# A change to a kernel

A Trainium2 kernel in raw Bass. Each change is traced through the code before it is run; then its result is given, and at the end why.

## The inputs

From the reference program:

~~~python
kernel_name = 'mk_gnn_preln_d4_gnn_r64_111ab1'
~~~

The reference program's inputs, by name, type and shape:

~~~text
x: float32 [100000, 64]
src: int32 [50000]
dst: int32 [50000]
edge_type_16: int32 [50000]
L0_gnn_weight: float32 [16, 64, 64]
L1_gnn_Wl: float32 [3, 64, 64]
L1_gnn_Wr: float32 [3, 64, 64]
L1_gnn_b: float32 [3, 64]
L2_gnn_weight1: float32 [64, 64]
L2_gnn_weight2: float32 [64, 64]
L3_gnn_Wl1: float32 [128, 64]
L3_gnn_bl1: float32 [128]
L3_gnn_Wr1: float32 [128, 64]
L3_gnn_br1: float32 [128]
L3_gnn_att1: float32 [4, 32]
L3_gnn_bias1: float32 [128]
L3_gnn_Wl2: float32 [64, 128]
L3_gnn_bl2: float32 [64]
L3_gnn_Wr2: float32 [64, 128]
L3_gnn_br2: float32 [64]
L3_gnn_att2: float32 [1, 64]
L3_gnn_bias2: float32 [64]
~~~

## The kernel

This version passes the check below. Parts that the changes do not touch are left out, as marked.

~~~python
from contextlib import ExitStack
import numpy as np
import concourse.bass as bass
from concourse import mybir
ALU = mybir.AluOpType
ACT = mybir.ActivationFunctionType
F32 = mybir.dt.float32
F16 = mybir.dt.float16
I32 = mybir.dt.int32
AX_X = mybir.AxisListType.X
P = 128
N = 100000
# ... lines 13 to 21 left out
GROUPS = C // G4
# ... lines 23 to 57 left out
def build_program(nc, x, src, dst, etype, w0, wl, wr, wb, w1, w2, gwl1, gbl1, gwr1, gbr1, gatt1, gbias1,
                  gwl2, gbl2, gwr2, gbr2, gatt2, gbias2, out):
    with ExitStack() as ctx:
# ... lines 61 to 94 left out
        G = sb("G", [P, 2, C * D])
# ... lines 96 to 100 left out
        AT = sb("AT", [P, 2, 512])
        SX = sb("SX", [P, 2, 1024])
        XC = sb("XC", [P, C * D])
# ... lines 104 to 178 left out
        s_turned, s_copied = sem("groups_transposed"), sem("transposed_copied")
# ... lines 180 to 186 left out
        s_exp, s_elu = sem("exponentials_made"), sem("elu_made")
# ... lines 188 to 211 left out
        ALL = GROUPS * CHUNKS
        def edge_units(v):
            made = [("step0", v), ("back2", v - 3)], [("step1", v - 1), ("sum", v - 1), ("back1", v - 2)], [("step2", v - 2), ("back0", v - 1)]
            return [[(stage, u) for stage, u in part if 0 <= u < ALL] for part in made]
        EDGE_UNITS = [unit for v in range(ALL + 3) for part in edge_units(v) for unit in part]
# ... lines 217 to 248 left out
        IN_LAYERS = Nodes([t[0:NP_, 0:NW] for t in upper] + [spare[0:NP_, j * NW:(j + 1) * NW] for j in range(3)],
                          [SX[0:NP_, j, :] for j in range(2)],
# ... lines 251 to 253 left out
        IN_ATT2 = Nodes([flat[0][0:NP_, j * NW:(j + 1) * NW] for j in range(7)],
# ... lines 255 to 257 left out
                        [[SX[:, k, 0:NW4] for k in range(2)], [SX[:, k, 512:512 + NW4] for k in range(2)],
# ... lines 259 to 264 left out
        def node_units(v, first=EARLY_GROUPS, end=NGROUPS):
            made = [("turn", v), ("step0", v - 1), ("step1", v - 2), ("step2", v - 3), ("back", v - 4)]
            return [(stage, first + w) for stage, w in made if 0 <= w < end - first]
# ... lines 268 to 285 left out
        FEATS_AT_ONCE = 8
# ... lines 287 to 293 left out
        HOT_P = [SX[:].bitcast(F16)[:, b, 0:HOT_COLS * P].rearrange("p (j n) -> p j n", n=P) for b in range(2)]
# ... lines 295 to 297 left out
        MASKED = [SX[:].rearrange("p b n -> p (b n)"), EE[:, 6:, :].rearrange("p k t -> p (k t)")[:, 0:2048]]
        counts, before = {}, {}
# ... lines 300 to 305 left out
        for k, layer in enumerate(LAYERS):
            normed = k >= 2
            plan(layer, ld=TURNS * 16, res=normed * TURNS * 16, st=(1 + normed) * TURNS * 16, tot=TURNS * 16, gath=TURNS * 16 * G4,
                 scan=CHUNKS, ready=GROUPS * CHUNKS + 1, group=GROUPS * CHUNKS + 1, done=(CHUNKS + 2) * normed, ln=normed, carry=1,
                 patch=(2 + normed) * 16, patched=(1 + normed) * 16)
        plan("att1", ld=TURNS * 16, st=TURNS * 16, gath=TURNS * 16 * G4, ready=CHUNKS, group=GROUPS * CHUNKS, patch=16)
        plan("sum1", ld=TURNS * 16, st=TURNS * 16, scan=C * CHUNKS, ready=2 * ALL + 1, group=GROUPS * CHUNKS + 1, carry=1,
             patch=16, patched=32)
        plan("att2", ld=TURNS * 16, done=CHUNKS, patch=16)
        plan("sum2", ld=2 * TURNS * 16, st=TURNS * 16, ready=ALL, carry=1, patch=32, patched=16)
# ... lines 316 to 319 left out
        for name in ("att1", "soft1", "sum1", "sum1 patch", "att2", "soft2", "sum2", "sum2 patch"):
# ... lines 321 to 323 left out
        SUM_LAG = 2
# ... lines 325 to 329 left out
        ELU = [AT[:, 0, :], AT[:, 1, :], XC[:, 0:512], XC[:, 512:1024]]
        TURNED_IN = (0, 1, 4, 5)
# ... lines 332 to 353 left out
        def _(sp):
# ... lines 355 to 432 left out
            def products_out(phase):
                def wait(i, b):
                    sp.wait_ge(s_out, before[phase, "group"] + AHEAD + GROUPS * (i + 1))
# ... lines 436 to 454 left out
            def layer_program(k, layer):
# ... lines 456 to 467 left out
                def body(i, b, last_it, first=False, more=True):
# ... lines 469 to 473 left out
                    if more:
                        sp.wait_ge(s_copied, before[layer, "group"] + GROUPS * (i + 1))
                        right_in(i + 2, b)
                    if not normed:
                        sp.wait_ge(s_out, before[layer, "group"] + AHEAD + GROUPS * (i + 1))
# ... lines 479 to 538 left out
            def sums(i, it, b, more=True):
                sp.wait_ge(s_scan, before["sum1", "scan"] + C * (i + 1))
# ... lines 541 to 543 left out
                products_out("sum1")(i, b)
# ... lines 545 to 547 left out
            for b in range(2):
                sums(CHUNKS - 2 + b, TURNS - 1, b, more=False)
                sp.wait_ge(s_rows[b], 32 * (TURNS + 1))
                sp.wait_ge(s_st[b], before["sum1", "st"] + 16 * TURNS)
            barrier()
            patched("sum1", 2)
# ... lines 554 to 599 left out
        def _(pool):
# ... lines 601 to 644 left out
                    settle()
                    with pool.Fori(0, TURNS) as it:
                        for b in range(2):
                            step.reset()
                            w = 2 * it + b
                            step(pool.tensor_copy(w_record, record[:, bass.ds(w * (4 * C), 4 * C)]))
                            step(pool.tensor_copy(w_place, places[:, bass.ds(w * C, C)]))
                            for j in range(C):
                                pool.indirect_dma_start(sort_rows, bass.IndirectOffsetOnAxis(ap=w_place[:, j:j + 1], axis=0),
                                                        w_record[:, 4 * j:4 * j + 4], None, bounds_check=ROWS - 1,
                                                        oob_is_err=False).then_inc(s_place[b], 16)
                            pool.wait_ge(s_place[b], bit * (TURNS * 16 * C) + it * (16 * C) + 16 * C)
                            settle()
                    pool.dma_start(record, sort_rows.rearrange("(p t) k -> p (t k)", t=TILES)).then_inc(s_move, 16)
                    moved_in_pass(3)
                    pool.drain().then_inc(s_moved, 1)
                step.reset()
            pool.wait_ge(s_order, 1)
            def keep_rows(turn):
                b, to = turn % 2, (xsrc, xdst)[turn // PCHUNKS]
                pool.wait_ge(s_pg[b], 16 * PC * (turn // 2 + 1))
                pool.dma_start(chunk(to, turn % PCHUNKS, PC * D), PG[:, b, :]).then_inc(s_pst[b], 16)
            for turn in range(2 * PCHUNKS):
                b, idx = turn % 2, (srci, dsti)[turn // PCHUNKS]
                if turn >= 2:
                    pool.wait_ge(*kept_rows(turn - 2))
                for j in range(PC):
                    at = turn % PCHUNKS * PC + j
                    gather(PG[:, b, j * D:(j + 1) * D], x, idx[:, at:at + 1], N - 1, s_pg[b])
                    if j == PC // 2 and turn and turn - 1 not in SP_KEEPS:
                        keep_rows(turn - 1)
            keep_rows(2 * PCHUNKS - 1)
            for b in range(2):
                pool.wait_ge(*kept_rows(2 * PCHUNKS - 2 + b))
            pool.wait_ge(s_info, 16)
            def after(phase):
                pool.wait_ge(bar, 4 * BAR[phase])
            def scatter(of, table_, idx, bound, signal):
                return pool.indirect_dma_start(table_, bass.IndirectOffsetOnAxis(ap=idx, axis=0), of, None,
                                               bounds_check=bound, oob_is_err=False).then_inc(signal, 16)
            at_tail, to_tail, last_tail = colsi[:, IX_FTG:IX_FTG + 1], colsi[:, IX_FT:IX_FT + 1], colsi[:, IX_LAST:IX_LAST + 1]
            to_tail4, last_tail4 = colsi[:, IX_FT4:IX_FT4 + 1], colsi[:, IX_LAST4:IX_LAST4 + 1]
            pool.iota(EE[:, 3, :].bitcast(I32), pattern=[[1, TILES]], base=0, channel_multiplier=TILES).then_inc(s_rows_id, 1)
            gather(PG[:, 0, 0:2], node_info, colsi[:, IX_LASTQ:IX_LASTQ + 1], P * LOB * HI - 1, s_patch)
            for t in range(TILES):
                if t == TILES - 48:
                    after("prep")
                    gather(XB[:, 0, 0:D], by_row(resid[0]), at_tail, ROWS - 1, s_first)
                if t == TILES - 24:
                    pool.wait_ge(s_fnorm, 1)
                    scatter(O[:, 0, 0:D], states[0], to_tail, ROWS - 1, s_fput)
                    scatter(XB[:, 0, 0:D], by_row(resid[0]), to_tail, ROWS - 1, s_fput)
                gather(INFO[:, t, :], node_info, srcq[:, t:t + 1], P * LOB * HI - 1, s_infog if t < INFO_LEFT else s_info_left)
            pool.wait_ge(s_fput, 32)
            def gathers(phase, table_, idx, free):
                for i in range(CHUNKS):
                    b = i % 2
                    if i >= 2:
                        free(i, i // 2, b)
                    at = (i if phase in LAYERS else CHUNKS - 1 - i) * C
                    for j in range(C):
                        gather(G[:, b, j * D:(j + 1) * D], table_, idx[:, at + j:at + j + 1], table_.shape[0] - 1, s_g[b][j // G4])
            for k, layer in enumerate(LAYERS):
                normed = k >= 2
                after(layer)
                gathers(layer, states[k][0:2 * ROWS, :], srcq, lambda i, it, b: pool.wait_ge(s_scan, before[layer, "scan"] - 1 + i))
                after(layer + " patch")
                gather(R[:, 0, 0:D], by_row(total[k + 1]), at_tail, ROWS - 1, s_patch)
                gather(HH[:, 0, D:D2], states[k][0:2 * ROWS, :], at_tail, ROWS - 1, s_patch)
                if normed:
                    gather(XB[:, 0, 0:D], by_row(resid[k - 2]), at_tail, ROWS - 1, s_patch)
                    pool.wait_ge(s_done, before[layer, "done"] + CHUNKS + 2)
                else:
                    pool.wait_ge(s_out, before[layer, "group"] + AHEAD + GROUPS * CHUNKS + 1)
                if k < 3:
                    scatter(O[:, 0, 0:D], states[k + 1], to_tail, ROWS - 1, s_patched)
                else:
                    scatter(O[:, 0, 0:D], states[3], to_tail4, 3 * ROWS - 1, s_patched)
                if normed:
                    scatter(XB[:, 0, 0:D], by_row(resid[k - 1]), to_tail, ROWS - 1, s_patched)
# ... lines 725 to 730 stand in the diff
            scatter(O[:, 0, 0:D], states_l2, to_tail, ROWS - 1, s_patched)
            scatter(O[:, 0, C * D:C * D + D], by_row(table_r2), to_tail, ROWS - 1, s_patched)
            after("att2")
            gather(VB[:], by_row(table_r2), last_tail, ROWS - 1, s_patch)
            for i in range(CHUNKS):
                if i >= 4:
                    pool.wait_ge(s_kept_near[i % 4], 16 * (i // 4))
                at = (CHUNKS - 1 - i) * C
                for j in range(C):
                    gather(NEAR[i % 4][:, j * D:(j + 1) * D], states_l2, dsti[:, at + j:at + j + 1], ROWS, s_near[i % 4])
            after("sum2")
            for i in range(CHUNKS):
                b = i % 2
                for j in range(C):
                    if j % G4 == 0:
                        pool.wait_ge(s_ready, before["sum2", "ready"] + GROUPS * i + j // G4 + 1)
                    scatter(O[:, b, j * D:(j + 1) * D], out, dstq[:, i * C + j:i * C + j + 1], N - 1, s_sc[b])
            after("sum2 patch")
            gather(R[:, 0, 0:D], by_row(total_g2), at_tail, ROWS - 1, s_patch)
            gather(XB[:, 0, 0:D], by_row(resid[2]), at_tail, ROWS - 1, s_patch)
            pool.wait_ge(s_sm, SM_STEPS)
            scatter(O[:, 0, 0:D], out, colsi[:, IX_OUT:IX_OUT + 1], N - 1, s_patched)
            pool.wait_ge(s_patched, counts["patched"])
        @block.vector
        def _(dve):
            step = Chain(dve, chv)
            barrier = Barrier(dve)
            cast, tt, ts = dve.tensor_copy, dve.tensor_tensor, dve.tensor_scalar
            def col(k):
                return cols[:, k:k + 1]
            def coli(k):
                return colsi[:, k:k + 1]
            step(dve.memset(zeroh[:], 0.0))
            step(dve.memset(ones[:], 1.0))
            step(dve.memset(epsc[:], EPS))
            step(dve.memset(onec[:], 1.0))
            dve.wait_ge(s_const, 5)
            step(cast(iota_h[:], XC[:, 0:HI + 1].bitcast(I32)))
            step(cast(relc[:], XC[:, 0:RELS // 2].bitcast(I32)))
            step(ts(relc[0:D], relc[0:D], 2.0, None, ALU.mult))
            step(ts(relc[D:P], relc[D:P], 2.0, 1.0, ALU.mult, ALU.add))
            dve.wait_ge(s_dst, 16 * 3)
            step(cast(number, dsti[:]))
            step(dve.memset(few[:], -1.0))
            step(tt(one[:, 1:], number[:, 0:TILES - 1], number[:, 1:], ALU.is_gt))
            step(dve.memset(one[:, 0:1], 0.0))
            dve.tensor_reduce(few[:, 0:1], one, AX_X, ALU.max).then_inc(s_ends, 1)
            dve.wait_ge(s_met, 1)
            ends, out_of_order = all_sums[0:1, :], masked[0:1, :]
            step(cast(ends, PS[0:1, 7, 0:P]))
            step(dve.memset(out_of_order, 0.0))
            step(tt(out_of_order[:, 1:], ends[:, 0:P - 1], PS[0:1, 7, P + 1:2 * P], ALU.is_gt))
            step(tt(out_of_order, out_of_order, PS[0:1, 7, 2 * P:3 * P], ALU.max))
            step(dve.tensor_reduce(few[0:1, 2:3], out_of_order, AX_X, ALU.max))
            cast(few[0:1, 3:4].bitcast(I32), few[0:1, 2:3]).then_inc(s_asked, 1)
            dve.wait_ge(s_asked, SETUP_ASKS)
            disorder = dve.value_load(few[0:1, 3:4].bitcast(I32), min_val=0, max_val=1)
            step.reset()
            with dve.If(disorder > 0):
                dve.wait_ge(s_in, 16 * 6)
                dve.wait_ge(s_moved, 1)
                step(cast(number, as_int.bitcast(I32)))
                for k, of in enumerate((dsti[:], dsti[:], srci[:], tmp[:].bitcast(I32))):
                    step(cast(fields_of[:, k, :], of))
                step(dve.memset(place, 1.0))
                with dve.Fori(0, BITS) as bit:
                    step.reset()
                    key = fields_of[:, 0, :]
                    step(ts(as_int.bitcast(I32), key, 1, None, ALU.bitwise_and))
                    step(cast(one, as_int.bitcast(I32)))
                    step(ts(key, key, 1, None, ALU.logical_shift_right))
                    step(ts(as_int, one, -1.0, 1.0, ALU.mult, ALU.add))
                    step(dve.memset(place, 1.0))
                    step(dve.tensor_tensor_scan(out=zeros, data0=place, data1=as_int, initial=0.0, op0=ALU.mult, op1=ALU.add))
                    cast(few[:, 0:1], zeros[:, TILES - 1:TILES]).then_inc(s_asked, 1)
                    dve.wait_ge(s_moved, bit * PASS_ASKS + 2)
                    step(dve.memset(few[:, 6:7], 0.0))
                    step(dve.tensor_reduce(few[:, 1:2], all_sums, AX_X, ALU.add))
                    step(tt(masked, all_sums, before_me, ALU.mult))
                    step(dve.tensor_reduce(few[:, 2:3], masked, AX_X, ALU.add))
# ... lines 811 to 961 left out
            def scans(out_, in_, flags, initial, width, n=C, backward=False):
                order = slice(None, None, -1) if backward else slice(None)
# ... lines 964 to 967 left out
            def by_parts(out_, in0, in1, op, size=G4):
                n = out_.shape[1]
                for at in range(0, n, size):
                    some = slice(at, min(at + size, n))
                    last = tt(out_[:, some], in0[:, some], in1[:, some], op)
# ... lines 973 to 1081 left out
            def source_rows(some, part):
                tail_at, out_of_src = INFO[:, some, 0], INFO[:, some, 1]
                row, own, s_p, s_t, spare_, of_dst = tmp[:, some], EE[:, 3, some], SRC_P[:, some], SRC_T[:, some], EE[:, 10, some], EE[:, 2, some]
# ... lines 1085 to 1088 left out
                step(cast(srcq[:, some], row))
# ... lines 1090 to 1100 left out
                step(cast(srci[:, some], own))
                step(cast(of_dst, dsti[:, some]))
                step(ts(row, row, float(ROWS), None, ALU.min))
                step(cast(dsti[:, some], row))
                step(tt(of_dst, of_dst, tail[:, some], ALU.mult))
                step(dve.scalar_tensor_tensor(out=of_dst, in0=rest[:, some], scalar=FAR, in1=of_dst, op0=ALU.mult, op1=ALU.add))
                step(cast(dstq[:, some], of_dst))
                dve.wait_ge(s_deg_root, part + 1)
                step(dve.reciprocal(rs_src[:, some], rs_src[:, some]))
            dve.wait_ge(s_infog, 16 * INFO_LEFT)
            source_rows(slice(0, INFO_LEFT), 0)
            dve.wait_ge(s_info_left, 16 * (TILES - INFO_LEFT))
            source_rows(slice(INFO_LEFT, TILES), 1)
# ... lines 1114 to 1117 left out
            def operands(k, i, b, g):
                some = slice(g * G4, (g + 1) * G4)
                r, (left, right) = cut(R[:, b, 0:CD])[:, some], (half[:, some] for half in halves(b, C))
# ... lines 1121 to 1131 left out
            def new_states(k, layer, part, i, b, first, n):
                some, rows_ = slice(first, first + n), slice(first * D, (first + n) * D)
                total_, spread_, dev, inv, shift, diff = (t[:, some] for t in RLN)
                stats_ = RSTATS[:, some]
                at = RNORMS + (k - 2) * (CHUNKS + 1) + part
                dve.wait_ge(s_out, before[layer, "group"] + AHEAD + GROUPS * i + (first + n) // G4)
# ... lines 1138 to 1189 left out
            for k, layer in enumerate(LAYERS):
                normed = k >= 2
                def rows_of(i, it, b, between=None):
# ... lines 1193 to 1195 left out
                    for g in range(GROUPS):
                        dve.wait_ge(s_g[b][g], before[layer, "gath"] + 16 * G4 * (it + 1))
                        if k == 3:
                            some = cut(G[:, b, g * G4 * D:(g + 1) * G4 * D])
                            step(tt(some, some, over(rs_src[:, bass.ds(i * C + g * G4, G4)], D), ALU.mult))
# ... lines 1201 to 1262 left out
                if normed:
                    dve.wait_ge(s_out, before[layer, "group"] + AHEAD + GROUPS * CHUNKS + 1)
# ... lines 1265 to 1299 left out
                for h in range(heads):
                    step(dve.scalar_tensor_tensor(out=Z[:, h, :], in0=first_seg[:], scalar=tz[:, 6, h:h + 1], in1=Z[:, h, :], op0=ALU.mult, op1=ALU.add))
                if spread:
                    for h in range(heads):
                        step(dve.tensor_tensor_scan(out=Y[:, h, ::-1], data0=rest[:, ::-1], data1=Z[:, h, ::-1], initial=0.0, op0=ALU.mult, op1=ALU.max))
                    ts(tz[:, 7, 0:heads], Y[:, 0:heads, 0], col(FT_HAS), None, ALU.mult).then_inc(s_sm, 1)
                    dve.wait_ge(s_sm, at + 10)
                    step(cast(tz[:, 5, 0:heads], PS[:, 3, 0:heads]))
                    for h in range(heads):
                        step(dve.scalar_tensor_tensor(out=Y[:, h, :], in0=last_seg[:], scalar=tz[:, 5, h:h + 1], in1=Y[:, h, :], op0=ALU.mult, op1=ALU.max))
                    return
                step(ts(Z[:, 0:heads, :], Z[:, 0:heads, :], 1e-16, None, ALU.add))
                step(dve.reciprocal(Z[:, 0:heads, :], Z[:, 0:heads, :]))
                step(tt(Y[:, 0:heads, :], Z[:, 0:heads, :], first_tail[:].unsqueeze(1).broadcast_to([P, heads, TILES]), ALU.mult))
                step(dve.tensor_reduce(tz[:, 5, 0:heads], Y[:, 0:heads, :], AX_X, ALU.add))
            def back(i):
                return i * (-1) + (CHUNKS - 1)
            dve.wait_ge(s_patch, before["att1", "patch"] + 16)
            step(cast(HH[:, 1, D:D2], VB[:]))
            def spread(phase, i, it, b, to, initial):
                dve.wait_ge(s_ld[b], before[phase, "ld"] + 16 * (it + 1))
                at = bass.ds(back(i) * C, C)
                step(by_parts(cut(XB[:, b, :]), cut(XB[:, b, :]), over(tail[:, at], D), ALU.mult))
                step(cast(st[:, 0, :], rest[:, at]))
                return scans(to, cut(XB[:, b, :]), st[:, 0, :], initial, D, backward=True)
            def operands1(i, it, b):
                step.reset()
                spread("att1", i, it, b, halves(b, C)[1], HH[:, 1 - b, D:D2]).then_inc(s_ready, 1)
                dve.wait_ge(s_ready, before["att1", "ready"] + 1 + i)
                step(dve.memset(col(SCR), 0.0))
            def scores1(i, it, b):
                dve.wait_ge(s_st[b], before["att1", "st"] + 16 * it)
                step(dve.memset(col(SCR), 0.0))
                for g in range(GROUPS):
                    k = (g + b * GROUPS) % 2
                    at = before["att1", "group"] + GROUPS * i + g
                    dve.wait_ge(s_sums, GROUPS * i + g + 1)
                    dve.scalar_tensor_tensor(out=SX[:, k, 0:512], in0=SX[:, k, 0:512], scalar=0.2, in1=SX[:, k, 0:512],
                                             op0=ALU.mult, op1=ALU.max).then_inc(s_leaky, 1)
                    dve.wait_ge(s_mult, at + 1 + AHEAD)
                    tt(cut(O[:, b, g * 512:(g + 1) * 512], D2), cut(PS[:, 6 + k, :], D2), bl1b[:].unsqueeze(1).broadcast_to([P, G4, D2]),
                       ALU.add).then_inc(s_out, 1)
                dve.wait_ge(s_scored, GROUPS * i + GROUPS)
                step(cast(Ea[:, :, bass.ds(back(i) * C, C)].rearrange("p h j -> p j h"), cut(PS[:, 2 + b, 0:C * HEADS], HEADS)))
            operands1(0, 0, 0)
            with dve.Fori(0, TURNS - 1) as it:
                operands1(2 * it + 1, it, 1)
                scores1(2 * it, it, 0)
                operands1(2 * it + 2, it + 1, 0)
                scores1(2 * it + 1, it, 1)
            operands1(CHUNKS - 1, TURNS - 1, 1)
            scores1(CHUNKS - 2, TURNS - 1, 0)
            scores1(CHUNKS - 1, TURNS - 1, 1)
            step.reset()
            barrier()
            softmax(HEADS, Ea, Eb, Ec, 0, spread=True)
            barrier()
            def weights(i, k):
                some, z = Ea[:, :, i * C:(i + 1) * C], Eb[:, :, i * C:(i + 1) * C]
                if 3 * i + k:
                    dve.wait_ge(s_rscaled, ALPHAS_BEFORE + 3 * i + k)
                if k == 0:
                    made = ts(z, z, 1e-16, None, ALU.add)
                elif k == 1:
                    made = dve.reciprocal(z, z)
                else:
                    made = tt(some, some, z, ALU.mult)
                made.then_inc(s_rscaled, 1)
            def weigh(n, half):
                i, g = divmod(n, GROUPS)
                b, first = i % 2, g * G4 + half * (G4 // 2)
                if g == 0 and half == 0:
                    dve.wait_ge(s_rscaled, ALPHAS_BEFORE + 3 * (i + 1))
                    dve.wait_ge(s_ld[b], before["sum1", "ld"] + 16 * (i // 2 + 1))
                rows_ = head_rows(XL[b][:, first * D2:(first + G4 // 2) * D2])
                share = Ea[:, :, i * C + first:i * C + first + G4 // 2].rearrange("p h j -> p j h").unsqueeze(3).broadcast_to(
                    [P, G4 // 2, HEADS, D2 // HEADS])
                tt(rows_, rows_, share, ALU.mult).then_inc(s_ready, 1)
            def sum_row(n, q):
                i, g = divmod(n, GROUPS)
                b, j = i % 2, g * G4 + q
                if j == 0 and i >= 2:
                    dve.wait_ge(s_st[b], before["sum1", "st"] + 16 * (i // 2))
                if q % 2 == 0:
                    dve.wait_ge(s_ready, before["sum1", "ready"] + 2 * n + q // 2 + 1)
                if i + j:
                    dve.wait_ge(s_scan, before["sum1", "scan"] + i * C + j)
# ... lines 1387 to 1420 stand in the diff
                step(dve.memset(REST[k], 0.0))
            dve.nop().then_inc(s_rest, 1)
            step(cast(by_feature(HH[:, 0, 0:CD])[:, :, 0], VB[:]))
            def node_slot(at):
                for j in slots_at(at):
                    k = EARLY + j
                    if j >= 1 and k - 1 < NCHUNKS:
                        node_scale(k - 1)
                    if k < NCHUNKS:
                        node_stats(k)
                    if j >= NLAG:
                        node_add(k - NLAG)
            def scores2(i, b):
                step.reset()
                one, two = HH[:, 0, 0:CD], HH[:, 1, 0:CD]
                at = slice((CHUNKS - 1 - i) * C, (CHUNKS - i) * C)
                dve.wait_ge(s_ld[b], before["att2", "ld"] + 16 * (i // 2 + 1))
                turned = by_feature(XC[:])
                step(by_parts(turned, XB[:, b, :].rearrange("p (t f) -> p f t", f=D), tail[:, at].unsqueeze(1).broadcast_to([P, D, C]), ALU.mult, FEATS_AT_ONCE))
                step(dve.scalar_tensor_tensor(out=turned[:, :, C - 1], in0=by_feature(one)[:, :, 0], scalar=rest[:, at.stop - 1:at.stop],
                                              in1=turned[:, :, C - 1], op0=ALU.mult, op1=ALU.add))
                node_slot(4 * i)
                dve.wait_ge(s_rest, i + 2)
                flags = REST[i % 2].rearrange("p f t -> p (f t)")
                for f in range(0, CD, FEATS_AT_ONCE * C):
                    some = slice(f, f + FEATS_AT_ONCE * C)
                    last = dve.tensor_tensor_scan(out=one[:, some][:, ::-1], data0=flags[:, some][:, ::-1], data1=XC[:, some][:, ::-1], initial=0.0,
                                                  op0=ALU.mult, op1=ALU.add)
                last.then_inc(s_scan2, 1)
                node_slot(4 * i + 1)
                dve.wait_ge(s_near[i % 4], 16 * C * (i // 4 + 1))
                step(dve.memset(col(SCR), 0.0))
                dve.wait_ge(s_scan2, i + 1)
                step(by_parts(cut(two), cut(NEAR[i % 4]), one.rearrange("p (f t) -> p t f", t=C), ALU.add))
                for g in range(GROUPS):
                    some = two[:, g * G4 * D:(g + 1) * G4 * D]
                    last = dve.scalar_tensor_tensor(out=some, in0=some, scalar=0.2, in1=some, op0=ALU.mult, op1=ALU.max)
                step(last)
                node_slot(4 * i + 2)
                step(by_parts(cut(two), cut(two), attb2[:].unsqueeze(1).broadcast_to([P, C, D]), ALU.mult))
                dve.tensor_reduce(Eb[:, 0, at], cut(two), AX_X, ALU.add).then_inc(s_done, 1)
                node_slot(4 * i + 3)
            for i in range(CHUNKS):
                scores2(i, i % 2)
            step.reset()
            barrier()
            softmax(1, Eb, Ea, Ec, SM_SECOND)
            barrier()
            def result(r, o, xb, n, inverse):
                step(by_parts(cut(o), cut(r), inverse, ALU.mult))
                step(by_parts(cut(o), cut(o), bias2b[:].unsqueeze(1).broadcast_to([P, n, D]), ALU.add))
                return by_parts(cut(o), cut(o), cut(xb), ALU.add)
            def weighted2(i, it, b, first=False):
                step.reset()
                dve.wait_ge(s_ld[b], before["sum2", "ld"] + 32 * (it + 1))
                if not first:
                    dve.wait_ge(s_st[b], before["sum2", "st"] + 16 * it)
                    dve.wait_ge(s_sc[b], it * (16 * C))
                step(dve.memset(col(SCR), 0.0))
                for g in range(GROUPS):
                    rows_, at = slice(g * G4 * D, (g + 1) * G4 * D), bass.ds(i * C + g * G4, G4)
                    some = cut(G[:, b, rows_])
                    step(tt(some, some, over(Eb[:, 0, at], D), ALU.mult))
                    for j in range(g * G4, (g + 1) * G4):
                        row_before = R[:, b, (j - 1) * D:j * D] if j else R[:, 1 - b, CD - D:CD]
                        step(dve.scalar_tensor_tensor(out=R[:, b, j * D:(j + 1) * D], in0=row_before, scalar=same[:, bass.ds(i * C + j, 1)],
                                                      in1=G[:, b, j * D:(j + 1) * D], op0=ALU.mult, op1=ALU.add))
                    result(R[:, b, rows_], O[:, b, rows_], XB[:, b, rows_], G4, over(Ec[:, 0, at], D)).then_inc(s_ready, 1)
            for b in range(2):
                weighted2(b, 0, b, first=True)
            paired(dve, TURNS, weighted2, start=1)
            step.reset()
            barrier()
            dve.wait_ge(s_patch, before["sum2", "patch"] + 32)
            dve.wait_ge(s_carry, before["sum2", "carry"] + 1)
            step(tt(R[:, 0, 0:D], R[:, 0, 0:D], PS[:, 3, 0:D], ALU.add))
            result(R[:, 0, 0:D], O[:, 0, 0:D], XB[:, 0, 0:D], 1, over(tz[:, 5, 0:1], D)).then_inc(s_sm, 1)
            barrier()
        @block.tensor
        def _(pe):
# ... lines 1501 to 1591 left out
            for v in range(ALL + 3):
                if v + 1 < ALL:
# ... lines 1594 to 1597 left out
                if v < ALL:
# ... lines 1599 to 1601 left out
                if v < ALL:
# ... lines 1603 to 1612 left out
            def turn(phase, i, b, g, n=G4, freed=None):
                if phase in LAYERS or phase == "sum1":
# ... lines 1615 to 1619 left out
                if 2 <= g < GROUPS:
                    pe.wait_ge(*(freed(i, g - 2) if freed else (s_copied, before[phase, "group"] + GROUPS * i + g - 1)))
# ... lines 1622 to 1624 left out
                last.then_inc(s_turned, 1)
            def multiply(phase, i, b, g, weights, bias, width, n=G4, to_bank=None, ready=None):
                k = (g + b * GROUPS) % 2
                at = before[phase, "group"] + GROUPS * i + g
                if ready is None:
                    pe.wait_ge(s_copied, before[phase, "group"] + GROUPS * i + g + 1)
# ... lines 1631 to 1677 left out
            for k, layer in enumerate(LAYERS):
# ... lines 1679 to 1683 left out
                made = products(layer, *how, beside=early_nodes if k >= 2 else None)
                def counted(i, it, b):
# ... lines 1686 to 1690 left out
                    made(i, it, b)
# ... lines 1692 to 1695 left out
                else:
                    for i in range(CHUNKS):
                        made(i, i // 2, i % 2)
# ... lines 1699 to 1705 left out
            def sums1(i, b, g):
                k = (g + b * GROUPS) % 2
                at = before["att1", "group"] + GROUPS * i + g
# ... lines 1709 to 1715 left out
            def scored1(i, b, g):
                k = (g + b * GROUPS) % 2
                pe.wait_ge(s_leaky, GROUPS * i + g + 1)
                for q in range(G4):
                    at = (g * G4 + q) * HEADS
                    last = pe.matmul(PS[:, 2 + b, at:at + HEADS], SX[:, k, q * P:(q + 1) * P], ATTD[:], start=True, stop=True,
# ... lines 1722 to 1751 left out
            def turn1(n, rows_, width=G4):
                if n >= 4:
                    pe.wait_ge(s_exp, n - 3)
                for q in range(width):
                    last = pe.transpose(PS[:, TURNED_IN[n % 4], q * P:(q + 1) * P], rows_[:, q * D2:(q + 1) * D2], ident[:])
                last.then_inc(s_turned, 1)
            def multiply1(n, width=G4):
                k = n % 2
                pe.wait_ge(s_elu, n + 1 + AHEAD)
                pe.wait_ge(s_out, before["sum1", "group"] + n + 1)
                for q in range(width):
                    pe.matmul(PS[:, 6 + k, q * D2:(q + 1) * D2], ELU[n % 4][:, q * P:(q + 1) * P], WG2[:], start=q == 0, stop=False,
# ... lines 1764 to 1766 left out
            for n in range(ALL + 2):
                if n < ALL:
                    i, g = divmod(n, GROUPS)
                    pe.wait_ge(s_scan, before["sum1", "scan"] + G4 * (n + 1))
# ... lines 1771 to 1775 left out
            pe.wait_ge(s_ready, before["sum1", "ready"] + 2 * ALL + 1)
            turn1(ALL, HH[:, 0, 0:D2], 1)
            multiply1(ALL, 1)
# ... lines 1779 to 1789 left out
        def _(act):
# ... lines 1791 to 1895 left out
            for v in range(GROUPS * (CHUNKS + 2)):
                if v + 1 < ALL:
# ... lines 1898 to 1904 left out
                if v < ALL:
# ... lines 1906 to 1913 left out
            for part, some in enumerate((slice(0, INFO_LEFT), slice(INFO_LEFT, TILES))):
                act.wait_ge(s_deg_in, part + 1)
                act.activation(rs_src[:, some], INFO[:, some, 1], ACT.Sqrt).then_inc(s_deg_root, 1)
            barrier()
            def copy(phase, i, b, g, n=G4):
                k = (g + b * GROUPS) % 2
                at = before[phase, "group"] + GROUPS * i + g
                act.wait_ge(s_turned, at + 1)
                act.wait_ge(s_mult, at + 1)
                act.copy(AT[:, k, 0:n * P], PS[:, 4 + k, 0:n * P]).then_inc(s_copied, 1)
            def multiplied(phase, i, g):
                act.wait_ge(s_mult, before[phase, "group"] + GROUPS * i + g + 1 + AHEAD)
# ... lines 1926 to 2047 left out
            def score_sums(phase, i, b, g):
# ... lines 2049 to 2052 left out
                act.activation(SX[:, k, 0:512], PS[:, k, :], ACT.Identity, bias=blc[:, 0:1]).then_inc(s_sums, 1)
            def scores1(i, it, b):
                def left(g):
                    act.wait_ge(s_g[b][g], before["att1", "gath"] + 16 * G4 * (it + 1))
                    some = slice(g * G4, (g + 1) * G4)
                    act.copy(cut(HH[:, b, :], D2)[:, some, 0:D], cut(G[:, b, :])[:, some]).then_inc(s_left, 1)
# ... lines 2059 to 2071 left out
            def exponential(n, width=G4):
                some, turned_ = slice(0, width * P), PS[:, TURNED_IN[n % 4], 0:width * P]
                act.wait_ge(s_turned, before["sum1", "group"] + n + 1)
                if n >= 4:
                    act.wait_ge(s_mult, before["sum1", "group"] + AHEAD + n - 3)
                act.activation(ELU[n % 4][:, some], turned_, ACT.Relu, bias=bias1c[:])
                act.wait_ge(s_elu, n + 1)
                act.activation(SX[:, n % 2, some], turned_, ACT.Exp, bias=bias1c[:]).then_inc(s_exp, 1)
            def second_operands(n, width=G4):
# ... lines 2081 to 2084 left out
                act.wait_ge(s_mult, before["sum1", "group"] + n + 1 + AHEAD)
# ... lines 2086 to 2089 left out
            for n in range(ALL + 2):
                if n < ALL:
# ... lines 2092 to 2095 left out
            exponential(ALL, 1)
            second_operands(ALL, 1)
# ... lines 2098 to 2142 left out
~~~

## The check

Each version is built for the chip and then run in the instruction-level simulator with its race detector on. The run must end, and the outputs must be finite and agree with the reference within bounds. A version can fail by a data race, a semaphore race, a deadlock, NaN or inf, wrong values, a read of memory that it has not written, or a refusal by the build. The simulator fills memory that was never written with NaN and refuses most reads of bytes that still belong to an earlier tile.

## Change 1, to the kernel above

~~~diff
--- before.py
+++ after.py
@@ -725,6 +725,11 @@
             after("att1")
             gather(VB[:], states[3], last_tail4, 3 * ROWS - 1, s_patch)
             gathers("att1", states[3], srci, lambda i, it, b: pool.wait_ge(s_left, GROUPS * (i - 1)))
+            after("soft1")
+            for n in range(ALL):
+                pool.wait_ge(s_exp, n + 1)
+                pool.scalar_tensor_tensor(out=ELU[n % 4], in0=SX[:, n % 2, 0:512], scalar=1.0, in1=ELU[n % 4],
+                                          op0=ALU.min, op1=ALU.add).then_inc(s_elu, 1)
             after("sum1 patch")
             gather(HH[:, 0, 0:D2], by_row(total_g1, D2), at_tail, ROWS - 1, s_patch)
             pool.wait_ge(s_out, before["sum1", "group"] + AHEAD + GROUPS * CHUNKS + 1)
@@ -1387,34 +1392,27 @@
                 row_before = R[:, b, (j - 1) * D2:j * D2] if j else R[:, 1 - b, (C - 1) * D2:]
                 dve.scalar_tensor_tensor(out=R[:, b, j * D2:(j + 1) * D2], in0=row_before, scalar=same[:, i * C + j:i * C + j + 1],
                                          in1=XL[b][:, j * D2:(j + 1) * D2], op0=ALU.mult, op1=ALU.add).then_inc(s_scan, 1)
-            def elu(n, some):
-                dve.wait_ge(s_exp, n + 1)
-                return dve.scalar_tensor_tensor(out=ELU[n % 4][:, some], in0=SX[:, n % 2, some], scalar=1.0, in1=ELU[n % 4][:, some],
-                                                op0=ALU.min, op1=ALU.add)
             dve.sem_inc(s_elu, AHEAD)
             for k in range(3):
                 weights(0, k)
             for half in range(2):
                 weigh(0, half)
-            for n in range(ALL + SUM_LAG):
+            for n in range(ALL):
                 i, g = divmod(n, GROUPS)
                 for q in range(G4):
-                    if n < ALL:
-                        sum_row(n, q)
-                    if q < 2 and n + 1 < ALL:
-                        weigh(n + 1, q)
+                    sum_row(n, q)
+                    if q % 2 == 0 and n + 1 < ALL:
+                        weigh(n + 1, q // 2)
                     if q == 1 and 1 <= g <= 3 and i + 1 < CHUNKS:
                         weights(i + 1, g - 1)
-                    if q >= 2 and n >= SUM_LAG:
-                        made = elu(n - SUM_LAG, slice((q - 2) * 256, (q - 1) * 256))
-                        if q == 3:
-                            made.then_inc(s_elu, 1)
             step.reset()
             barrier()
             dve.wait_ge(s_patch, before["sum1", "patch"] + 16)
             dve.wait_ge(s_carry, before["sum1", "carry"] + 1)
             tt(HH[:, 0, 0:D2], HH[:, 0, 0:D2], PS[:, 3, 0:D2], ALU.add).then_inc(s_ready, 1)
-            elu(ALL, slice(0, P)).then_inc(s_elu, 1)
+            dve.wait_ge(s_exp, ALL + 1)
+            dve.scalar_tensor_tensor(out=ELU[ALL % 4][:, 0:P], in0=SX[:, ALL % 2, 0:P], scalar=1.0, in1=ELU[ALL % 4][:, 0:P],
+                                     op0=ALU.min, op1=ALU.add).then_inc(s_elu, 1)
             barrier()
             dve.wait_ge(s_patch, before["att2", "patch"] + 16)
             for k in range(2):
~~~

### Trace

1. Hunks, in order.
 - Pool: after the att1 gathers, `after("soft1")` and a loop `for n in range(ALL)` are added. Each trip waits `s_exp >= n + 1`, reads `SX[:, n % 2, 0:512]` and `ELU[n % 4]`, writes `ELU[n % 4]`, and increments `s_elu`.
 - Vector: the helper `elu` goes, and with it `dve.wait_ge(s_exp, n + 1)` inside the loop. The loop runs `ALL` trips instead of `ALL + SUM_LAG`. `weigh(n + 1, 1)` moves from q = 1 to q = 2.
 - Vector tail: the last ELU (n = ALL, width P) is written out in place, with its `s_exp` wait.

2. Is the new operand set legal on Pool? `ELU = [AT[:, 0, :], AT[:, 1, :], XC[:, 0:512], XC[:, 512:1024]]` and `SX` are all `sb` buffers, so no PSUM is touched. The Trainium skill's PSUM page forbids GpSimd any PSUM operand, and none is here. Shapes are [128, 512] on every side. Whether the builder takes `scalar_tensor_tensor` on this engine is not shown; no printed line refuses it.

3. Does Pool see finished data? Scalar writes Relu into `ELU[n % 4]`, then Exp into `SX[:, n % 2]` with `then_inc(s_exp, 1)`. Pool waits `s_exp >= n + 1`: n = 0 needs 1, n = 5 needs 6. Scalar's queue is strict FIFO, and the increment sits on the later instruction of that engine. Both inputs are under that one count.

4. Could Scalar overwrite a slot Pool still reads? Exp n waits `s_elu >= n + 1`. Vector gives `AHEAD` at the start; the name `SUM_LAG = 2` is printed but the value of `AHEAD` is not. With AHEAD = 2, Exp 2 waits 3, which needs ELU 0, the last user of SX slot 0. Relu n waits `s_mult` at `AHEAD + n - 3`, so multiply n - 4, the reader of the same ELU slot, is done, and that multiply waited for Pool's ELU by `s_elu, n + 1 + AHEAD`. These slots are covered.

5. `s_elu` now has two incrementing engines. Can increments swap? At the start, Exp 0 waits `s_elu >= 1`, which only Vector's `sem_inc` can give, and Pool acts after `s_exp`. At the end, Vector's ELU ALL waits `s_exp >= ALL + 1`, which needs `s_turned` from `turn1(ALL, ...)`. That call stands after PE's loop `range(ALL + 2)`, whose two extra trips leave room for the multiplies up to ALL - 1, each waiting for `s_elu`. The multiply calls are in left-out lines, but the lag fits. The increments come in a chain.

6. Is there a deadlock through Pool's position? Pool is issuing nothing else that sum1 needs: its next work is `after("sum1 patch")`. Its loop needs `s_exp` only. Scalar needs `s_turned`, PE needs `s_scan` from Vector, and Vector no longer needs any of them inside the loop. No cycle appears.

7. The moved `weigh`. At trip n, q = 0 issues half 0 of n + 1 and q = 2 issues half 1. `sum_row(n + 1, 2)` waits `s_ready >= 2(n + 1) + 2`, and both halves were issued in trip n. The order of increments is unchanged, half 0 then half 1. `weights(i + 1, g - 1)` keeps its place, and half 0 at the chunk edge keeps its place too. This closes.

8. What went with the removed wait? Vector's loop used to wait `s_exp >= n - SUM_LAG + 1` in trip n, at q = 2. Exp m follows `act.wait_ge(s_turned, ... + m + 1)`, so PE had finished transposing group m. This held Vector to within a few groups of PE. What remains in the Vector loop: `s_rscaled`, `s_ready` and `s_scan` (its own counts), `s_ld[b]`, and `s_st[b]`.

9. Question: what keeps `sum_row` from overwriting `R[:, b]` while PE still reads it? `turn1(n, rows_)` transposes `rows_` after `s_scan >= G4 * (n + 1)`; its argument in the loop is on left-out lines, but the rows that `s_scan` counts are those of `R`. `sum_row` for chunk i writes `R[:, i % 2]`, the same bytes as chunk i - 2. At j = 0 it waits `s_st[b] >= 16 * (i // 2)`. That count is one store per chunk, while the products drain on `s_rows[b]` at 32 per turn, so `s_st` reads as the store of the `R` sums. It says the DMA has read `R`, not that PE has.

10. By hand. Chunk 0 fills `R[:, 0]`, chunk 1 fills `R[:, 1]`, then chunk 2, row 0 needs `s_st[0] >= 16` and row 0 rewrites `R[:, 0, 0:D2]`. Before, trip n = 2·GROUPS - 1 had waited for Exp 2·GROUPS - 3, beyond chunk 0's last group GROUPS - 1 for any GROUPS of 2 or more. Now PE's `turn1` may sit on `pe.wait_ge(s_exp, n - 3)`, behind Pool's slower ELUs, still in chunk 0. Middle chunk i is the same picture against chunk i - 2.

11. Does the load of `XL` close it indirectly? `weigh` for chunk i waits `s_ld[b]` for a load that goes with `sums(i - 2)`. If that load were issued after `products_out("sum1")(i - 2, b)`, the wait `s_out >= AHEAD + GROUPS * (i - 1)` would prove chunk i - 2 transposed. If it stands in the lines just before `products_out`, only chunk i - 3 is proven. The placing line is left out. The printed layer body issues its load `right_in(i + 2, b)` before its `s_out` wait. The same arrangement leaves the last groups of chunk i - 2 unordered, with Vector writing and PE reading one `R` buffer.

12. End of phase. PE's waits on `s_elu` precede its barrier, so Pool's last writes to `AT` and `XC` precede the reuse by att2. That is fine even though Pool takes no part in the barrier.

13. Weighing. The Pool handshakes on `SX`, `ELU` and `s_elu` hold. The weak place is the lost `s_exp` wait on Vector, which was the only printed order from PE's transposes back to `sum_row`'s rewriting of `R`. The remaining waits prove the store, and prove PE's reads only if the unseen `XL` load follows the products. The forecast is a data race on `R` between Vector and PE; the residual chance is that the load's unseen place closes it.

Verdict before the run: it fails with a data race (chance of passing: 33 in 100).

### Result

The version was refused by the build.

~~~text
ValueError: I-11290: Engine Pool is invalid for TensorScalarPtr instruction. Must be DVE. A scalar_tensor_tensor runs only on the Vector engine (DVE), and the compiler refuses the program. Use nc.vector.scalar_tensor_tensor
  line 2139, in kernel: build_program(nc, *args, out)
  line 599, in build_program: @block.gpsimd
  line 731, in _: pool.scalar_tensor_tensor(out=ELU[n % 4], in0=SX[:, n % 2, 0:512], scalar=1.0, in1=ELU[n % 4],
~~~

## Trying a fix

The build refuses the `pool.scalar_tensor_tensor` that change 1 adds in the Pool loop: its TensorScalarPtr form must be on DVE. Step 2 left this open. The value wanted is min(SX, 1) + ELU, so a repair that stays on Pool needs legal Pool instructions for both halves. A `tensor_scalar` takes the minimum in `SX`, then a `tensor_tensor` adds it into `ELU`; `step` orders the second behind the first, and only the second raises `s_elu`. Exp n + 2 and multiply n therefore still wait for the finished pair. The tail's form stays on Vector, where it is legal. Steps 8 to 11 also show a lost order: chunk i rewrites `R[:, b]` of chunk i - 2, whose last Exp is number GROUPS * (i - 1) - 1. A wait for `s_exp >= GROUPS * (i - 1)` supplies it.

~~~diff
--- before.py
+++ after.py
@@ -727,8 +727,9 @@
             gathers("att1", states[3], srci, lambda i, it, b: pool.wait_ge(s_left, GROUPS * (i - 1)))
             after("soft1")
+            step.reset()
             for n in range(ALL):
                 pool.wait_ge(s_exp, n + 1)
-                pool.scalar_tensor_tensor(out=ELU[n % 4], in0=SX[:, n % 2, 0:512], scalar=1.0, in1=ELU[n % 4],
-                                          op0=ALU.min, op1=ALU.add).then_inc(s_elu, 1)
+                step(pool.tensor_scalar(SX[:, n % 2, 0:512], SX[:, n % 2, 0:512], 1.0, None, ALU.min))
+                pool.tensor_tensor(ELU[n % 4], SX[:, n % 2, 0:512], ELU[n % 4], ALU.add).then_inc(s_elu, 1)
             after("sum1 patch")
             gather(HH[:, 0, 0:D2], by_row(total_g1, D2), at_tail, ROWS - 1, s_patch)
@@ -1386,4 +1387,5 @@
                 if j == 0 and i >= 2:
                     dve.wait_ge(s_st[b], before["sum1", "st"] + 16 * (i // 2))
+                    dve.wait_ge(s_exp, GROUPS * (i - 1))
                 if q % 2 == 0:
                     dve.wait_ge(s_ready, before["sum1", "ready"] + 2 * n + q // 2 + 1)
~~~

The refused form is gone, and the two halves meet through `step`. The new `s_exp` wait asks only for groups whose sums are already made, less than the removed wait asked, so it should close no cycle. The risks are whether Pool accepts `tensor_scalar` with an immediate, and whether its unseen `Chain` behaves outside the sorting branch as Vector's does. The `s_elu` handshakes keep their counts. A pass is likely. Chance of passing: 77 in 100.

The patched version passed the check.

The build takes `tensor_scalar` and `tensor_tensor` on Pool, and the check passes (the patched version was not run on a chip), so the patch cures the fault. One fused instruction becomes two. That Exp n + 2 waits for the pair rests on `AHEAD`, whose value is left out. The wait in `sum_row` was not tested alone and rests on a left-out argument of `turn1`; the transposes' own count, `s_turned`, would be enough.

## Why change 1 failed

An operation has to exist on the engine that issues it, whatever memory its operands lie in; for `scalar_tensor_tensor` the ban comes from the build's message. Before the change these lines were safe because `elu` issued the operation on `dve`, in halves of 256 columns. The build stopped at the call, so none of the new loop's waits or buffers was exercised in the refused version.

On a chip. The build refuses this version, so no program exists and nothing reaches a chip.

The trace in hindsight. Step 2 left the deciding question open. It settled PSUM and shapes, noted that the builder's view of `scalar_tensor_tensor` on Pool was not shown, and went on as if it were allowed. The printed code gave a warning: every other printed use is on `dve`, and the diff itself moves one from `dve` to `pool`. Only the message states the ban.

Steps 8 to 11 named a second fault, `sum_row` rewriting `R[:, b]` before PE has transposed chunk i - 2. The removed wait in trip n was for `s_exp >= n - 1`, and all of chunk i - 2 needs `GROUPS * (i - 1)` groups. Step 10 has one slip: Exp 2·GROUPS - 3 lies beyond GROUPS - 1 only from 3 groups up; with 2 it is that same group, which still covers it. Step 6 says too much when it frees Vector of the other engines: Vector still waits for `s_st[b]`, and SP reaches the store of chunk i - 2 only after the `s_out` wait of `products_out` for chunk i - 3. That wait asks only for older groups, so it closes no cycle.

The patched version adds an order for it, and no run left it out while the build accepted the rest. Whether the race is real also depends on the left-out argument of `turn1` and on the left-out place of the `XL` load, so it is likely but not shown. Step 13's forecast of a data race named the wrong failure, for the build came first.

To carry over. When a change moves an instruction to another engine, check first that this operation exists on that engine, apart from its operands' memory and shapes; a fused `scalar_tensor_tensor` cannot go from Vector to Pool.
